# A change to a kernel

A Trainium2 kernel in raw Bass. Each change is traced through the code before it is run; then its result is given, and at the end why.

## The inputs

From the reference program:

~~~python
kernel_name = 'mk_metaformer_d4_conv_nhwc128_r4_2532b5'
~~~

The reference program's inputs, by name, type and shape:

~~~text
x: float32 [1, 128, 128, 32]
L0_conv_ln_in_w: float32 [32]
L0_conv_ln_in_b: float32 [32]
L0_conv_Wga: float32 [32, 32]
L0_conv_bga: float32 [32]
L0_conv_Wla: float32 [32, 32]
L0_conv_bla: float32 [32]
L0_conv_Wgb: float32 [32, 32]
L0_conv_bgb: float32 [32]
L0_conv_Wlb: float32 [32, 32]
L0_conv_blb: float32 [32]
L0_conv_ln_o_w: float32 [32]
L0_conv_ln_o_b: float32 [32]
L0_conv_Wgo: float32 [32, 32]
L0_conv_bgo: float32 [32]
L0_conv_Wlo: float32 [32, 32]
L0_conv_blo: float32 [32]
L0_ffn_gate_w: float32 [16, 32]
L0_ffn_gate_b: float32 [16]
L0_ffn_weight1: float32 [16, 33, 128]
L0_ffn_weight2: float32 [16, 129, 32]
L1_conv_mask: float32 [1, 128, 128]
L1_conv_w_ap: float32 [32, 32]
L1_conv_b_ap: float32 [32]
L1_conv_w_ag: float32 [32, 32]
L1_conv_b_ag: float32 [32]
L1_conv_w_bp: float32 [32, 32]
L1_conv_b_bp: float32 [32]
L1_conv_w_bg: float32 [32, 32]
L1_conv_b_bg: float32 [32]
L1_conv_w_g: float32 [32, 32]
L1_conv_b_g: float32 [32]
L1_conv_w_z: float32 [32, 32]
L1_conv_b_z: float32 [32]
L1_conv_ln_in_w: float32 [32]
L1_conv_ln_in_b: float32 [32]
L1_conv_ln_out_w: float32 [32]
L1_conv_ln_out_b: float32 [32]
L1_ffn_W: float32 [32, 32]
L1_ffn_V: float32 [32, 32]
L1_ffn_gamma: float32 [32]
L1_ffn_beta: float32 [32]
L2_conv_W: float32 [9, 32, 32]
L2_ffn_W: float32 [32, 32]
L2_ffn_V: float32 [32, 32]
L2_ffn_gamma: float32 [32]
L2_ffn_beta: float32 [32]
L3_conv_norm_g: float32 [32]
L3_conv_norm_b: float32 [32]
L3_conv_w1: float32 [32, 64]
L3_conv_b1: float32 [64]
L3_conv_w2: float32 [32, 64]
L3_conv_b2: float32 [64]
L3_conv_wg: float32 [32, 32]
L3_conv_bg: float32 [32]
L3_conv_onorm_g: float32 [32]
L3_conv_onorm_b: float32 [32]
L3_conv_wo: float32 [32, 32]
L3_conv_bo: float32 [32]
L3_ffn_router_w: float32 [32, 8]
L3_ffn_router_b: float32 [8]
L3_ffn_expert_w: float32 [8, 32, 32]
L3_ffn_expert_b: float32 [8, 32]
~~~

## The kernel

This version passes the check below. Parts that the changes do not touch are left out, as marked.

~~~python
from contextlib import ExitStack
import concourse.bass as bass
from concourse import mybir
from concourse.alu_op_type import AluOpType as ALU
F32 = mybir.dt.float32
I32 = mybir.dt.int32
BF16 = mybir.dt.bfloat16
ACT = mybir.ActivationFunctionType
AX = mybir.AxisListType
N = 128
C = 32
G, S = 4, 32
NC = N * C
GC = G * C
BANK = 512
Q = 8
LAG = 2
LOADS = 4
SQ = S // Q
# ... lines 20 to 25 left out
HALF_ROWS = G * C // 2
# ... lines 27 to 41 left out
EPS, EPS_C = 1e-5, 1e-6
TRIS = ("L0", "L1", "L3")
# ... lines 44 to 70 left out
class Stage:
    def __init__(self, name, src, dst, scratch, eps, e2):
        self.name, self.s, self.at = name, {}, {}
# ... lines 74 to 79 left out
        self.wbank = self.wcol = 0
def build(nc, x_d, par_d, row_d, mask_d, w1_d, w2_d, w2l_d, out_d):
    with ExitStack() as ctx:
        def sb(name, shape, dt=F32):
            return ctx.enter_context(nc.sbuf_tensor(name, shape, dt))
        def sem(name):
            return ctx.enter_context(nc.semaphore(name))
        XR = sb("x_rows", [N, NC])
        XC = sb("x_cols", [N, NC])
        Z = sb("z", [N, NC])
        SQR = sb("squares", [N, NC])
        ZT = sb("z_t", [GC, S, N])
        AB = sb("ab", [N, 2 * NC])
        BT = ZT
        GATE = sb("gate", [N, NC])
        SIG = sb("sig", [N, SLOTS, 2 * GC])
        TMP = sb("tmp", [N, 2, 2 * BANK])
        par = sb("par", [GC, NPAR])
        row = sb("row", [1, NROW])
# ... lines 99 to 104 stand in the diff
        e16 = sb("e16", [E0, SEG, E0])
        m4 = sb("m4", [N, G])
        m2 = sb("m2", [N, 2])
        m8 = sb("m8", [N, SEG])
        cent = sb("cent", [GC, GC])
        same32 = sb("same32", [N, G, C])
        same16 = sb("same16", [N, SEG, E0])
        shift = sb("shift", [N, N])
        eps = sb("eps", [N, 4])
# ... lines 114 to 120 stand in the diff
        lnb_at = {l: sb(f"lnb_at_{l}", [C, GC]) for l in TRIS}
        last = sb("last", [C, G, C])
        gate_cent = sb("gate_cent", [GC, E0])
        fold = sb("fold", [GC, GC])
        gw = sb("gw", [GC, 2, N])
        PSUM = ctx.enter_context(nc.psum_tensor("psum", [N, 8 * BANK], F32))
        def bank(b, cols=BANK, n=1):
            return PSUM[:, b * BANK:b * BANK + (n - 1) * BANK + cols]
        def blocks(t):
            return t[:, 0:NC].rearrange("p (g s c) -> p g s c", g=G, s=S)
        def pcol(name, rows=GC):
            a, n = PAR[name]
            return par[0:rows, a:a + n]
# ... lines 134 to 136 left out
        ABt = AB[:, :].rearrange("p (a c n) -> p a c n", a=2, c=C)
        x_in = [sem(f"x_in{q}") for q in range(LOADS)]
        par_first = sem("par_first")
        par_in = sem("par_in")
        out_stored = sem("out_stored")
        const_pool = sem("const_pool")
        const_dve = sem("const_dve")
        const_act = sem("const_act")
        X_LOADED = [[(x_in[q * LOADS // Q], 16 * G)] for q in range(Q)]
        families = {
# ... lines 147 to 156 stand in the diff
        }
        shared = {}
        def stage(name, kinds, own="", src=None, dst=None, scratch=None, eps=0, e2=0.0):
            L = Stage(name, src, dst, scratch, eps, e2)
            for kind in kinds.split():
                if kind not in shared:
                    shared[kind] = [0, {}]
                    for word in families[kind].split():
                        shared[kind][1][word.split(":")[0]] = sem(f"{kind}_{word.split(':')[0]}")
                before, sems = shared[kind]
# ... lines 167 to 176 left out
        t0 = stage("L0", "norm weights ones tri", "bt_ps bt_act bt_dve", src=XC, scratch=XR, eps=0, e2=EPS)
        f0 = stage("F0", "scale turn", "w_gate w_dve lg_ps lg_act pad best top neg cand_ps cand fin mk_ps mk sel exp esum tot_ps tot w wt_ps"
                   " wt_act wt_dve pool_ps pl plt_ps plt h_ps h o_ps outm_ps outm y_ps done", src=XC, eps=1, e2=0.0)
        t1 = stage("L1", "norm weights ones tri", src=XC, scratch=XR, eps=0, e2=EPS)
        r1 = stage("R1", "scale turn rec", "g_ps g_y0 g_y1 g_edge_ps g_edge g_turned", src=XC, eps=1, e2=0.0)
        v1 = stage("V1", "turn_x", src=XC, dst=XR)
        sc = stage("SC", "norm turn", "pads w_dve w_pool conv row0 row1 kept size chk chk_ps flag g_conv g_row0 g_row1 g_turned"
                   " y_ps done", src=XR, eps=2, e2=0.0)
        v2 = stage("V2", "turn_x", src=XR, dst=XC)
        r2 = stage("R2", "scale turn rec", "g_ps g_y0 g_y1 g_edge_ps g_edge g_turned", src=XC, eps=1, e2=0.0)
        t3 = stage("L3", "norm weights ones tri", src=XC, scratch=XR, eps=0, e2=EPS)
        f3 = stage("F3", "norm ones turn", "w_dve w_pe rank hot rt_ps top diff sg e_ps e_mul e_half e_last e_quart e_sum done", src=XC, eps=1, e2=0.0)
        x_done = lambda L: [(L.s["done"], L.at["done"] + S // 4)]
        x_chunks = lambda L: [[(L.s["done"], L.at["done"] + q + 1)] for q in range(Q)]
# ... lines 191 to 193 left out
        t1.ready = [[(f0.s["done"], min(2 * (q % 4) + 2 + SEGI * (q // 4), SEGI // 2))] for q in range(Q)]
        r1.ready = x_chunks(t1)
        v1.ready = x_done(r1)
        sc.ready = [turned(v1)] * Q
        v2.ready = x_done(sc)
        r2.ready = [turned(v2)] * Q
        t3.ready = x_chunks(r2)
        f3.ready = x_chunks(t3)
        for L in (t0, t1, t3, f3):
            L.function = ACT.Sigmoid
        f0.function = ACT.Exp
        f0.outputs_of, r1.outputs_of = t0, t1
        t3.banks_free = x_done(r2)
        f3.early_banks_free = [(t3.s["o_mul"], t3.at["o_mul"] + S // 4 - 2)]
        f3.banks_free = [(t3.s["o_mul"], t3.at["o_mul"] + S // 4)]
        def ln_parts():
            return [stats[:, k, :].rearrange("p (q s g) -> p q s g", q=Q, g=G) for k in (0, 3)]
        def ln_moment(q, k):
            return moments[:, q, :, k].rearrange("p (s g) -> p s g", g=G)
        def over_c(t):
            return t.unsqueeze(3).to_broadcast([N, SQ, G, C])
        def by_block(t):
            return t[:, 0:NC].rearrange("p (s g c) -> p s g c", g=G, s=S)
        LN_STEPS = Q + LAG
        def last_channel(L):
            return C - 1 if "one" in L.s else C
        def ln_dve_step(dve, L, u):
            X4 = by_block(L.src) if L is sc else blocks(L.src).rearrange("p g s c -> p s g c")
            Z4 = by_block(Z)
            STD, RSTD = ln_parts()
            q, before = u, u - 1
            if 0 <= q < Q:
                wait_all(dve, L.ready[q])
                for s in range(SQ):
                    for g in range(0, G, 2):
                        k = s * G + g
                        m = dve.bn_stats(moments[:, q, k:k + 2, :].rearrange("p k m -> p (k m)"),
                                         X4[:, SQ * q + s, g:g + 2, :].rearrange("p g c -> p c g"))
                m.then_inc(L.s["moments"], 1)
            if 0 <= before < Q:
                r, c = slice(SQ * before, SQ * u), last_channel(L)
                dve.wait_ge(L.s["std"], L.at["std"] + before + 1)
                dve.reciprocal(RSTD[:, before], STD[:, before]).then_inc(L.s["rstd"], 1)
                if "centred" not in L.s:
                    return
                dve.wait_ge(L.s["moments"], L.at["moments"] + before + 1)
                dve.tensor_tensor(Z4[:, r, :, 0:c], X4[:, r, :, 0:c],
                                  ln_moment(before, 1).unsqueeze(3).to_broadcast([N, SQ, G, c]), ALU.subtract)\
                    .then_inc(L.s["centred"], 1)
        def ln_act_step(act, L, u):
            STD, _ = ln_parts()
            q = u
            if 0 <= q < Q:
                act.wait_ge(L.s["moments"], L.at["moments"] + q + 1)
                act.activation(STD[:, q], ln_moment(q, 2), ACT.Sqrt, bias=eps[:, L.eps:L.eps + 1],
                               scale=(1.0 + L.e2) / C).then_inc(L.s["std"], 1)
                if q == Q - 1 and L.function is not None:
                    warm_table(act, L.function)
            q = u - LAG
            if 0 <= q < Q:
                act.wait_ge(L.s["zt_ps"], L.at["zt_ps"] + q + 1)
                dst = ZT[:, 4 * q:4 * q + 4, :]
                if L is sc:
                    dst = RIN[:, :, 4 * q:4 * q + 4].rearrange("p i n -> p n i")
                if L is r1 or L is r2:
                    dst = ZTIME[:, :, 4 * q:4 * q + 4].rearrange("p n s -> p s n")
                act.activation(dst, bank(q % 2).rearrange("p (s n) -> p s n", s=4), ACT.Copy).then_inc(L.s["zt"], 1)
        def ln_pool_step(pool, L, u):
            q = u - 1
            if 0 <= q < Q:
                Z4, r, c = by_block(Z), slice(SQ * q, SQ * (q + 1)), last_channel(L)
                if "centred" in L.s:
# ... lines 266 to 273 left out
                pool.tensor_tensor(Z4[:, r, :, 0:c], values[:, r, :, 0:c],
                                   RSTD[:, q].unsqueeze(3).to_broadcast([N, SQ, G, c]), ALU.mult).then_inc(L.s["z"], 1)
        def ln_dve(dve, L):
            for u in range(LN_STEPS):
                ln_dve_step(dve, L, u)
        def ln_act(act, L):
            warm_table(act, ACT.Sqrt)
            act.wait_ge(const_pool, POOL_CONSTS)
            for u in range(LN_STEPS):
                ln_act_step(act, L, u)
        def ln_pool(pool, L):
            for u in range(LN_STEPS):
# ... lines 286 to 293 left out
        def turn_pe(pe, L, b, src, ps="zt_ps", act="zt_act", dve="zt_dve"):
# ... lines 295 to 299 left out
        def turn_copy(eng, L, b, dst, done, ps="zt_ps"):
            eng.wait_ge(L.s[ps], L.at[ps] + b + 1)
            if b % 2:
                eng.tensor_copy(dst, bank(b % 2)).then_inc(L.s[done], 1)
            else:
                eng.activation(dst, bank(b % 2), ACT.Copy).then_inc(L.s[done], 1)
        AS_FREED = [6, 7, 2, 3, 4, 5]
        def wait_output_read(pe, L, b):
            T = L.outputs_of
            if T is not None and b % 2 == 0 and b < 6:
                pe.wait_ge(T.s["o_mul"], T.at["o_mul"] + S // 4 - 2 + b // 2)
        def block_of(t):
            return lambda s: t[:, s * GC:(s + 1) * GC]
        def turn_z_pe(pe, L, b):
# ... lines 314 to 318 left out
            for k in range(4):
                m = pe.transpose(bank(b % 2)[:, k * N:(k + 1) * N], block_of(Z)(4 * b + k), ident[:, :])
# ... lines 321 to 339 left out
        def consts_dve(dve):
            dve.wait_ge(const_pool, POOL_CONSTS)
            i3 = ident[:, :]
            dve.tensor_reduce(d32[:, :], i3.rearrange("p (g c) -> p c g", g=G), AX.X, ALU.add).then_inc(const_dve, 1)
            dve.tensor_reduce(m4[:, :], i3.rearrange("p (g c) -> p g c", g=G), AX.X, ALU.add).then_inc(const_dve, 1)
            dve.tensor_reduce(d16[:, :], i3.rearrange("p (s e) -> p e s", e=E0), AX.X, ALU.add).then_inc(const_dve, 1)
            dve.tensor_reduce(m8[:, :], i3.rearrange("p (s e) -> p s e", e=E0), AX.X, ALU.add).then_inc(const_dve, 1)
            dve.wait_ge(const_dve, 4)
            g_c = [N, G, C]
            dve.tensor_scalar(cent[:, :].rearrange("p (g c) -> p g c", g=G), m4[:, :].unsqueeze(2).to_broadcast(g_c),
                              -1.0 / C, None, ALU.mult).then_inc(const_dve, 1)
            dve.wait_ge(const_dve, 5)
            dve.tensor_tensor(cent[:, :], cent[:, :], ident[:, :], ALU.add).then_inc(const_dve, 1)
# ... lines 353 to 358 left out
            dve.wait_ge(const_dve, 10)
            dve.tensor_tensor(fold[:, :], fold[:, :], ident[:, :], ALU.add).then_inc(const_dve, 1)
            dve.tensor_tensor(m2[:, :], m4[:, 0:2], m4[:, 2:4], ALU.add).then_inc(const_dve, 1)
        def fold_biases(pe, out, w, b, lnb_at=None, w0=None):
            pe.matmul(out, fold[:, :], w, start=True, stop=False)
            if lnb_at is not None:
                pe.matmul(out, lnb_at, w0, start=False, stop=False)
            return pe.matmul(out, last[0:1, :, :], b, start=False, stop=True)
        def by_groups(w, k):
            shape = [GC, k, G, C]
# ... lines 369 to 374 stand in the diff
            dve.tensor_scalar(wotmp[l][:, GC:], pcol(f"{l}_wo"), pcol(f"{l}_low"), None, ALU.mult).then_inc(sm, 1)
            dve.tensor_scalar(lnb_at[l][:, :], last[:, :, :].rearrange("p g c -> p (g c)"), pcol(f"{l}_lnb", C), None,
                              ALU.mult).then_inc(sm, 1)
            dve.wait_ge(sm, L.at["w_half"] + 2)
            dve.tensor_tensor(wotmp[l][:, 0:GC].rearrange("p (g c) -> p g c", g=G),
                              wotmp[l][:, GC:].unsqueeze(1).to_broadcast([GC, G, C]),
                              m4[:, :].unsqueeze(2).to_broadcast([GC, G, C]), ALU.mult).then_inc(sm, 1)
        def tri_weights2_dve(dve, L):
            l, sm = L.name, L.s["w_dve"]
            dve.wait_ge(L.s["w_pe"], L.at["w_pe"] + 1)
            dve.wait_ge(const_dve, DVE_CONSTS)
# ... lines 386 to 393 stand in the diff
            l = L.name
            pe.wait_ge(const_dve, DVE_CONSTS)
            pe.wait_ge(L.s["w_half"], L.at["w_half"] + TRI_W)
            pe.matmul(bank(L.wbank)[:, 160:192], pcol(f"{l}_lob", C).to_broadcast([C, N]), pcol(f"{l}_wo", C),
                      start=True, stop=False)
            pe.matmul(bank(L.wbank)[:, 160:192], onesf[:, :], prow(f"{l}_bo"), start=False, stop=True)
            pe.matmul(bank(L.wbank)[:, 192:320], cent[:, :], wotmp[l][:, 0:GC], start=True, stop=True)
            if L is t0:
# ... lines 402 to 408 stand in the diff
        def slot(s):
            o = slot_bank(s) * BANK
            return PSUM[:, o:o + 2 * BANK].rearrange("p (h f) -> p h f", h=2)[:, :, 0:2 * 5 * C]\
                .rearrange("p h (g w) -> p h g w", g=2)
        def tri_pe(pe, L):
            l = L.name
            def project(s):
                pe.wait_ge(L.s["zt"], L.at["zt"] + (s // 4 + 1 if s < SLOTS - 1 else S // 4))
                if s >= SLOTS:
                    pe.wait_ge(L.s["lin"], L.at["lin"] + s - SLOTS + 1)
                for h in range(2):
                    rows = slice(h * HALF_ROWS, (h + 1) * HALF_ROWS)
                    m = pe.matmul(bank(slot_bank(s) + h, 2 * 5 * C), ZT[rows, s, :], wp[l][rows, :, :],
                                  start=True, stop=True)
                m.then_inc(L.s["proj"], 1)
            ahead = 4 if L.banks_free else 2
# ... lines 425 to 431 stand in the diff
            for s in range(SLOTS - 1, S):
                project(s)
            pe.wait_ge(L.s["lin"], L.at["lin"] + S)
            pe.wait_ge(L.s["zt"], L.at["zt"] + S // 4)
            lhs, rhs = ABt[:, 1], ABt[:, 0]
            if L is t0:
                lhs, rhs = BT, ABt[:, 0]
                for b in range(C // 4):
                    turn_pe(pe, L, b, lambda c: ABt[:, 1, c, :], "bt_ps", "bt_act", "bt_dve")
            for b in range(C // 4):
                if L is t0:
                    pe.wait_ge(L.s["bt_dve" if b % 2 else "bt_act"], L.at["bt_dve" if b % 2 else "bt_act"] + b // 2 + 1)
                if b >= 4:
                    pe.wait_ge(L.s["k_dve" if b % 2 else "k_act"], L.at["k_dve" if b % 2 else "k_act"] + b // 2 - 1)
                for k in range(4):
                    c = 4 * b + k
                    m = pe.matmul(bank(KB[b % 4])[:, k * N:(k + 1) * N], lhs[:, c, :], rhs[:, c, :],
                                  start=True, stop=True)
                m.then_inc(L.s["k_ps"], 1)
            def out_project(b):
                pe.wait_ge(L.s["kt"], L.at["kt"] + b + 1)
                if b >= 3:
                    pe.wait_ge(L.s["o_mul"], L.at["o_mul"] + b - 2)
# ... lines 455 to 461 stand in the diff
            pe.wait_ge(L.s["k_dve"], L.at["k_dve"] + 4)
            for b in range(S // 4):
                if b >= 2:
                    pe.wait_ge(L.s["kt"], L.at["kt"] + b - 1)
                for k in range(4):
                    m = pe.transpose(bank(b % 2)[:, k * N:(k + 1) * N], block_of(Z)(4 * b + k), ident[:, :])
                m.then_inc(L.s["kt_ps"], 1)
                if b >= 1:
                    out_project(b - 1)
# ... lines 471 to 477 stand in the diff
            src = bank(KB[b % 4]).rearrange("p (c g s) -> p c g s", c=4, g=G)
            if b % 2:
                eng.tensor_copy(out, src).then_inc(L.s["k_dve"], 1)
            else:
                eng.activation(out, src, ACT.Copy).then_inc(L.s["k_act"], 1)
        def tri_act(act, L, after):
            for s in range(S):
                act.wait_ge(L.s["proj"], L.at["proj"] + s + 1)
                act.activation(GATE[:, s * GC:(s + 1) * GC].rearrange("p (h g c) -> p h g c", h=2, g=2),
                               slot(s)[:, :, :, 4 * C:], ACT.Sigmoid).then_inc(L.s["gate"], 1)
                if s >= SLOTS:
                    act.wait_ge(L.s["lin"], L.at["lin"] + s - SLOTS + 1)
                act.activation(SIG[:, s % SLOTS, :].rearrange("p (h g w) -> p h g w", h=2, g=2),
                               slot(s)[:, :, :, 0:2 * C], ACT.Sigmoid).then_inc(L.s["sig"], 1)
            if L is t0:
                for b in range(0, C // 4, 2):
                    turn_copy(act, L, b, BT[:, 4 * b:4 * b + 4, :], "bt_act", "bt_ps")
# ... lines 495 to 516 stand in the diff
            return AB[:, :].rearrange("p (w g s) -> p g s w", g=G, s=S)[:, :, s, :]
        def gate_bias(eng, L, b):
            cols = slice(b * BANK, (b + 1) * BANK)
            eng.wait_ge(L.s["gate"], L.at["gate"] + 4 * b + 4)
            eng.tensor_tensor(L.scratch[:, cols].rearrange("p (n c) -> p n c", c=C),
                              GATE[:, cols].rearrange("p (n c) -> p n c", c=C),
                              bo[L.name][:, :].unsqueeze(1).to_broadcast([N, 16, C]), ALU.mult)\
                .then_inc(L.s["xg"], 1)
        def add_x(eng, L, b):
            x = L.scratch[:, b * BANK:(b + 1) * BANK].rearrange("p (s g c) -> p s g c", s=4, g=G)
            eng.wait_ge(L.s["xg"], L.at["xg"] + b + 1)
            eng.tensor_tensor(x, x, blocks(L.src)[:, :, 4 * b:4 * b + 4, :].rearrange("p g s c -> p s g c"), ALU.add)\
                .then_inc(L.s["xb"], 1)
        def masked_product(dve, s):
# ... lines 531 to 535 left out
            m.then_inc(t1.s["lin"], 1)
        def tri_dve(dve, L, after):
            for s in range(S):
                dve.wait_ge(L.s["sig"], L.at["sig"] + s + 1)
                sig = SIG[:, s % SLOTS, :].rearrange("p (h g w) -> p h g w", h=2, g=2)
                if L is t1:
# ... lines 542 to 545 left out
            if L is t0:
                for b in range(1, C // 4, 2):
                    turn_copy(dve, L, b, BT[:, 4 * b:4 * b + 4, :], "bt_dve", "bt_ps")
                    if b == 5:
                        tri_weights1_dve(dve, t1)
                tri_weights1_dve(dve, t3)
            for b in range(1, C // 4, 2):
                k_copy(dve, L, b)
                if L is t0 and b == 1:
                    rec_weights1_dve(dve, r1)
                if L is t0 and b == 3:
# ... lines 557 to 567 stand in the diff
            def out_gate(b):
                dve.wait_ge(L.s["o_rg"], L.at["o_rg"] + b + 1)
# ... lines 570 to 603 stand in the diff
                                       XB[:, b * BANK:(b + 1) * BANK].rearrange("p (s g c) -> p s g c", s=4, g=G),
                                       TMP[:, b % 2, 0:BANK].rearrange("p (s g c) -> p s g c", s=4, g=G), ALU.add)\
                        .then_inc(L.s["done"], 1)
                if after:
                    ln_pool_step(pool, after, t - TRI_LN)
        def turn_x_pe(pe, V):
            src = V.src[:, :].rearrange("p (n c) -> p c n", c=C)
            wait_all(pe, V.ready)
            for b in range(C // 4):
                if b >= 4:
                    pe.wait_ge(V.s["dve" if b % 2 else "act"], V.at["dve" if b % 2 else "act"] + b // 2 - 1)
                for k in range(4):
                    m = pe.transpose(bank(b % 4)[:, k * N:(k + 1) * N], src[:, 4 * b + k, :], ident[:, :])
                m.then_inc(V.s["ps"], 1)
        def turn_x_copy(eng, V, odd):
            dst = V.dst[:, :].rearrange("p (n c) -> p c n", c=C)
            for b in range(odd, C // 4, 2):
                eng.wait_ge(V.s["ps"], V.at["ps"] + b + 1)
                src = bank(b % 4).rearrange("p (c n) -> p c n", c=4)
                if odd:
                    eng.tensor_copy(dst[:, 4 * b:4 * b + 4, :], src).then_inc(V.s["dve"], 1)
                else:
                    eng.activation(dst[:, 4 * b:4 * b + 4, :], src, ACT.Copy).then_inc(V.s["act"], 1)
        LOG = AB[:, 0:SEGT + K0]
        REPL = AB[:, SEGT + K0:2 * (SEGT + K0)]
        PROB = SQR[:, 0:SEGT]
        WGT = SQR[:, SEGT:2 * SEGT]
# ... lines 631 to 643 left out
        def f0_weights_dve(dve):
            v = gw[:, :, :].rearrange("p q (b r e) -> p q b r e", b=G, r=2)
            dve.wait_ge(f0.s["w_gate"], f0.at["w_gate"] + 1)
            for q in range(2):
                dve.tensor_tensor(v[:, q, :, q, :], gate_cent[:, :].unsqueeze(1).to_broadcast([GC, G, E0]),
                                  m4[:, :].unsqueeze(2).to_broadcast([GC, G, E0]), ALU.mult).then_inc(f0.s["w_dve"], 1)
        def f0_pe(pe):
            L = f0
            pe.wait_ge(L.s["w_dve"], L.at["w_dve"] + 2)
            for b in range(-1, S // 4):
                if b + 1 < S // 4:
                    turn_z_pe(pe, L, b + 1)
                if b >= 0:
# ... lines 657 to 659 left out
                    m = pe.matmul(bank(AS_FREED[r]), gw[:, q, :], ZT[:, 4 * b:4 * b + 4, :], start=(q == 0), stop=(q == 1))
                    if q == 1:
                        m.then_inc(L.s["lg_ps"], 1)
            tri_weights_pe(pe, t1)
# ... lines 664 to 673 left out
            zi = Z[:, :].rearrange("p (r i g c) -> p i g r c", r=2, i=SEGI, g=G)
# ... lines 675 to 697 left out
            pe.wait_ge(L.s["plt"], L.at["plt"] + 1)
            pe.wait_ge(L.s["pad"], L.at["pad"] + 2)
            pe.wait_ge(par_in, PAR_LOADS)
            for e in range(E0):
                m = pe.matmul(bank(6)[:, 288 + e:289 + e], w1[:, e, :], hid[0:C + 1, 0, e:e + 1], start=True, stop=True)
            m.then_inc(L.s["h_ps"], 1)
            pe.wait_ge(L.s["h"], L.at["h"] + 1)
            for e in range(E0):
                m = pe.matmul(bank(6)[0:C, 320 + e:321 + e], w2[:, e, :], hid[:, 1, e:e + 1], start=True, stop=True)
            m.then_inc(L.s["o_ps"], 1)
# ... lines 708 to 714 stand in the diff
                    pe.wait_ge(L.s["done"], L.at["done"] + b - 3)
                for k in range(2):
                    i = 2 * b + k
                    m = pe.matmul(bank(2 + b % 4)[:, k * SEG * C:(k + 1) * SEG * C], WGT[:, i * N:(i + 1) * N],
                                  outm[:, :, :], start=True, stop=True)
                m.then_inc(L.s["y_ps"], 1)
        def f0_act(act):
            L = f0
            for b in range(4):
                act.wait_ge(L.s["lg_ps"], L.at["lg_ps"] + b + 1)
                act.activation(LOG[:, b * BANK:(b + 1) * BANK], bank(AS_FREED[b]), ACT.Identity, bias=pcol("gate_b"))\
# ... lines 726 to 743 left out
        def f0_dve(dve):
            L = f0
            for b in range(4):
                dve.wait_ge(L.s["lg_act"], L.at["lg_act"] + b + 1)
                dve.max(best[:, b * K0:(b + 1) * K0], LOG[:, b * BANK:(b + 1) * BANK]).then_inc(L.s["best"], 1)
# ... lines 749 to 770 left out
            dve.tensor_reduce(top[:, 1, :], seg.rearrange("p s k -> p k s"), AX.X, ALU.add).then_inc(L.s["sel"], 1)
            dve.wait_ge(L.s["sel"], L.at["sel"] + 1)
            dve.tensor_tensor(top[:, 2, :], top[:, 1, :], top[:, 0, :], ALU.mult).then_inc(L.s["sel"], 1)
            dve.tensor_scalar(top[:, 3, :], top[:, 1, :], -1.0, FAR, ALU.add, ALU.mult).then_inc(L.s["sel"], 1)
            dve.wait_ge(L.s["sel"], L.at["sel"] + 3)
            dve.tensor_tensor(top[:, 4, :], top[:, 2, :], top[:, 3, :], ALU.add).then_inc(L.s["sel"], 1)
# ... lines 777 to 781 left out
            for b in range(SEGI // 4):
                cols = slice(b * BANK, (b + 1) * BANK)
# ... lines 784 to 803 left out
            dve.tensor_reduce(pool32[:, :], PM.rearrange("p s c -> p c s"), AX.X, ALU.add).then_inc(L.s["pl"], 1)
            dve.wait_ge(L.s["pl"], L.at["pl"] + 2)
            dve.tensor_reduce(small[:, 7:8], pool32[:, :], AX.X, ALU.add).then_inc(L.s["pl"], 1)
# ... lines 807 to 811 left out
            dve.wait_ge(L.s["o_ps"], L.at["o_ps"] + 1)
            dve.tensor_tensor(o2[:, :, :], bank(6)[0:C, 320:320 + E0].unsqueeze(1).to_broadcast([C, SEG, E0]),
                              w2l[:, :].unsqueeze(1).to_broadcast([C, SEG, E0]), ALU.add).then_inc(L.s["plt"], 1)
# ... lines 815 to 819 left out
            for b in range(SEGI // 2):
                dve.wait_ge(L.s["y_ps"], L.at["y_ps"] + b + 1)
                for k in range(2):
                    x = xi[:, 2 * b + k]
                    i = dve.tensor_tensor(x, x, bank(2 + b % 4)[:, k * SEG * C:(k + 1) * SEG * C]
                                          .rearrange("p (s c) -> p s c", s=SEG), ALU.add)
                i.then_inc(L.s["done"], 1)
                if b % 2:
                    ln_dve_step(dve, t1, b // 2)
            for u in range(SEGI // 4, LN_STEPS):
                ln_dve_step(dve, t1, u)
# ... lines 831 to 842 left out
        for L in (r1, r2):
            rec_w[L.name] = {k: sb(f"{L.name}_{k}", [GC, GC]) for k in ("wbd", "wraw", "vt")}
            rec_w[L.name] |= {"wbn": wbn, "wbnt": wbnt}
        def rec_weights1_dve(dve, L):
# ... lines 847 to 849 left out
            dve.tensor_reduce(w_cent[:, 0:1], w, AX.X, ALU.add).then_inc(L.s["w_sum"], 1)
            dve.tensor_tensor(W["vt"][:, :].rearrange("p (g c) -> p g c", g=G),
                              pcol(f"{L.name}_VT").unsqueeze(1).to_broadcast(g_c), groups, ALU.mult).then_inc(L.s["w_half"], 1)
# ... lines 853 to 855 left out
            dve.scalar_tensor_tensor(out=W["wbd"][:, :].rearrange("p (g c) -> p g c", g=G),
                                     in0=w_cent[:, 1:].unsqueeze(1).to_broadcast(g_c), scalar=1.0 / C, in1=groups,
                                     op0=ALU.mult, op1=ALU.mult).then_inc(L.s["w_half"], 1)
        def rec_weights2_dve(dve, L):
            dve.wait_ge(L.s["w_pe"], L.at["w_pe"] + 1)
            dve.tensor_copy(rec_w[L.name]["wraw"][:, :], bank(L.wbank)[:, L.wcol:L.wcol + GC]).then_inc(L.s["w_dve"], 1)
        def rec_weights_pe(pe, L):
            pe.wait_ge(L.s["w_half"], L.at["w_half"] + 2)
            pe.transpose(bank(L.wbank)[:, L.wcol:L.wcol + GC], rec_w[L.name]["wbd"][:, :], ident[:, :])\
                .then_inc(L.s["w_pe"], 1)
        ZTIME = ZT[:, :, :].rearrange("p s f -> p (s f)").rearrange("p (n s) -> p n s", s=S)
# ... lines 867 to 872 left out
        def rec_pe(pe, L):
# ... lines 874 to 878 left out
            pe.wait_ge(L.s["w_dve"], L.at["w_dve"] + 1)
# ... lines 880 to 941 left out
            for b in range(4, S // 4):
                pe.wait_ge(L.s["done"], L.at["done"] + b - 3)
                turn_y(b).then_inc(L.s["y_ps"], 1)
        def rec_act(act, L):
            act.wait_ge(L.s["bnc"], L.at["bnc"] + 1)
            act.activation(mv[:, 6:7], mv[:, 5:6], ACT.Sqrt, bias=eps[:, 1:2]).then_inc(L.s["std1"], 1)
# ... lines 948 to 968 left out
        def rec_pool(pool, L):
            pool.wait_ge(L.s["z"], L.at["z"] + Q)
            for h in range(STREAMS):
                pool.memset(chunks(Y, CHUNK - WARM, h), 0.0).then_inc(L.s[f"step_y{h}"], 1)
        def set_flag(dve, L, differences, bound):
            dve.wait_ge(L.s["chk_ps"], L.at["chk_ps"] + 1)
            dve.tensor_reduce(flag_f[:, :], differences, AX.X, ALU.max).then_inc(L.s["flag"], 1)
            dve.wait_ge(L.s["flag"], L.at["flag"] + 1)
            dve.tensor_scalar(flag_i[:, :], flag_f[:, :], bound, None, ALU.is_gt).then_inc(L.s["flag"], 1)
        def rec_dve(dve, L, after):
            W = rec_w[L.name]
            for b in range(8):
                dve.wait_ge(L.s["wx_ps"], L.at["wx_ps"] + b + 1)
                dve.bn_stats(bns[:, b, :], bank(AS_FREED[b % 6])).then_inc(L.s["wx"], 1)
# ... lines 983 to 990 left out
            dve.tensor_tensor(mv[:, 4:5], mv[:, 3:4], mv[:, 1:2], ALU.add).then_inc(L.s["bn"], 1)
# ... lines 992 to 1016 left out
            dve.tensor_reduce(mv[:, 10:11], moved[:, :, :].rearrange("p b s -> p (b s)"), AX.X, ALU.max,
# ... lines 1018 to 1030 left out
            for b in range(1 + LN_STEPS if after else S // 4):
                if b < S // 4:
                    dve.wait_ge(L.s["y_ps"], L.at["y_ps"] + b + 1)
                    x = X4[:, :, 4 * b:4 * b + 4, :].rearrange("p g s c -> p s g c")
                    dve.tensor_tensor(x, x, bank(4 + b % 4).rearrange("p (s g c) -> p s g c", s=4, g=G), ALU.add)\
                        .then_inc(L.s["done"], 1)
                if after:
                    ln_dve_step(dve, after, b - 1)
# ... lines 1039 to 1046 left out
        def scan_weights_pool(pool):
            pool.memset(toep[:, :, :, :], 0.0).then_inc(sc.s["w_dve"], 1)
            pool.wait_ge(sc.s["w_dve"], sc.at["w_dve"] + 1)
# ... lines 1050 to 1062 left out
        def scan_pool(pool):
            L = sc
            pool.wait_ge(L.s["z"], L.at["z"] + Q)
# ... lines 1066 to 1071 left out
        def scan_pe(pe):
# ... lines 1073 to 1120 left out
            for b in range(4, NB // 4):
                pe.wait_ge(L.s["done"], L.at["done"] + b - 3)
                turn_rows(b).then_inc(L.s["y_ps"], 1)
        def scan_dve(dve):
            L = sc
            dve.wait_ge(L.s["zt"], L.at["zt"] + NB // 4)
            def row_step(off, h):
                return dve.scalar_tensor_tensor(
                    out=scan_rows(SCN[:, :, 1:1 + NB], off + 1, h),
                    in0=bank(2 + h, ROWS_S * NB).rearrange("p (k n) -> p k n", n=NB), scalar=0.0,
                    in1=scan_rows(RIN, off, h), op0=ALU.max, op1=ALU.add)
            for h in range(STREAMS):
                dve.wait_ge(L.s[f"row{h}"], L.at[f"row{h}"] + 1)
            for r, (first, steps, before) in enumerate(ROUNDS):
# ... lines 1135 to 1139 left out
                for k in range(steps):
# ... lines 1141 to 1143 left out
                    if r == 1 and k == 1:
                        dve.tensor_reduce(mv[:, 11:12], kept.rearrange("p k n -> p (k n)"), AX.X, ALU.max,
# ... lines 1146 to 1154 left out
            dve.tensor_reduce(mv[:, 10:11], differ, AX.X, ALU.max, apply_absolute_value=True).then_inc(L.s["chk"], 1)
# ... lines 1156 to 1168 left out
            for b in range(NB // 4):
                dve.wait_ge(L.s["y_ps"], L.at["y_ps"] + b + 1)
                x = XR[:, b * BANK:(b + 1) * BANK]
                dve.tensor_tensor(x, x, bank(4 + b % 4), ALU.add).then_inc(L.s["done"], 1)
# ... lines 1173 to 1177 left out
        M1, M2, DIF, W1S, W2S = (SQR[:, k * N:(k + 1) * N] for k in range(5))
# ... lines 1179 to 1184 left out
        HALVES = Z[:, :].rearrange("p (j e k f) -> p j e k f", j=4, e=E3 // 2, k=2)
        F3_LOGITS_READ = 6
        LOGITS = bank(6, n=2).rearrange("p (n e) -> p n e", e=E3)
        def f3_out(s):
            if s % 2:
                return PSUM[:, 4 * BANK:6 * BANK].rearrange("p (g e c) -> p e g c", g=G, e=E3)
            return PSUM[:, 0:G * BANK].rearrange("p (g f) -> p g f", g=G)[:, :, 0:E3 * C]\
                .rearrange("p g (e c) -> p e g c", e=E3)
        F3_COLS = E3 + E3 * C
        def f3_weights_pool(pool):
            for e in range(E3):
                pool.memset(rank[:, e:e + 1], float(E3 - e)).then_inc(f3.s["rank"], 1)
        def f3_weights_dve(dve):
            L = f3
            dve.wait_ge(L.s["w_pe"], L.at["w_pe"] + 1)
            src = bank(L.wbank)
            dve.tensor_tensor(wr[:, :, :], src[:, 0:E3].unsqueeze(1).to_broadcast([GC, G, E3]),
                              m4[:, :].unsqueeze(2).to_broadcast([GC, G, E3]), ALU.mult).then_inc(L.s["w_dve"], 1)
            dve.tensor_tensor(we[:, :, :], src[:, E3:F3_COLS].unsqueeze(1).to_broadcast([GC, 2, E3 * C]),
                              m2[:, :].unsqueeze(2).to_broadcast([GC, 2, E3 * C]), ALU.mult).then_inc(L.s["w_dve"], 1)
        def f3_weights_pe(pe):
            a, b = PAR["router"][0], ROW["router_b"][0]
            fold_biases(pe, bank(f3.wbank)[:, 0:F3_COLS], par[:, a:a + F3_COLS], row[0:1, b:b + F3_COLS])\
                .then_inc(f3.s["w_pe"], 1)
        def f3_pe(pe):
            L = f3
            pe.wait_ge(L.s["w_dve"], L.at["w_dve"] + 2)
            def route(b):
                pe.wait_ge(L.s["zt"], L.at["zt"] + b + 1)
                for s in range(4 * b, 4 * b + 4):
                    m = pe.matmul(bank(6 + s // 16)[:, s % 16 * G * E3:(s % 16 + 1) * G * E3], ZT[:, s, :], wr[:, :, :],
# ... lines 1216 to 1227 left out
            def expert(s):
                if s >= 2:
                    pe.wait_ge(L.s["e_mul"], L.at["e_mul"] + s - 1)
                if s % 2:
                    for q in range(2):
                        for h in range(2):
                            rows = slice(h * HALF_ROWS, (h + 1) * HALF_ROWS)
                            m = pe.matmul(bank(4 + h)[:, q * E3 * C:(q + 1) * E3 * C], ZT[rows, s, :], we[rows, q, :],
                                          start=True, stop=True)
                else:
                    for g in range(G):
                        rows = slice(g * C, (g + 1) * C)
                        m = pe.matmul(bank(g, E3 * C), ZT[rows, s, :], we[rows, g % 2, :], start=True, stop=True)
                m.then_inc(L.s["e_ps"], 1)
            def add_up(j):
# ... lines 1243 to 1249 left out
                if j >= 2:
                    pe.wait_ge(L.s["done"], L.at["done"] + j - 1)
# ... lines 1252 to 1263 left out
        def f3_act(act):
            L = f3
# ... lines 1266 to 1268 left out
        def f3_dve(dve):
            L = f3
            n = [0]
            sm = L.s["top"]
            def then(ins):
                n[0] += 1
                ins.then_inc(sm, 1)
                dve.wait_ge(sm, n[0])
# ... lines 1277 to 1281 left out
            def choose(logits, m, rm, hot, r, second=False):
                then(dve.tensor_reduce(m, logits, AX.X, ALU.max))
# ... lines 1284 to 1287 left out
                then(dve.tensor_reduce(rm, r, AX.X, ALU.max))
                then(dve.tensor_tensor(hot, r, per_e(rm), ALU.is_equal))
            choose(LOGITS, M1, R1M, RT[1], RANK1)
            then(dve.scalar_tensor_tensor(out=RT[2], in0=RT[1], scalar=-FAR, in1=LOGITS, op0=ALU.mult, op1=ALU.add))
# ... lines 1292 to 1295 left out
            then(dve.tensor_tensor(RT[4], RT[5], RT[3], ALU.add))
# ... lines 1297 to 1303 left out
            def add_pair(j):
                dve.wait_ge(L.s["e_sum"], L.at["e_sum"] + j + 1)
                dve.tensor_tensor(pair_x(j), pair_x(j), bank(6 + j % 2, 2 * GC).rearrange("p (s g c) -> p s g c", s=2, g=G),
                                  ALU.add).then_inc(L.s["done"], 1)
# ... lines 1308 to 1320 left out
        def half_sum(eng, s, done="e_half"):
            halves = WEIGHED[:, s % 4, :].rearrange("p (a e f) -> p a e f", a=2, f=GC)
            eng.tensor_tensor(HALVES[:, s // 2 % 4, :, s % 2, :], halves[:, 0], halves[:, 1], ALU.add)\
                .then_inc(f3.s[done], 1)
        def quarter_sum(eng, j, done="e_quart"):
            halves = HALVES[:, j % 4, :, 1, :]
            eng.tensor_tensor(halves[:, 0:2], halves[:, 0:2], halves[:, 2:4], ALU.add).then_inc(f3.s[done], 1)
        def f3_pool(pool):
            L = f3
# ... lines 1330 to 1339 left out
        for L, b, col in ((t0, 2, 0), (t1, 0, 0), (t3, 1, 0), (f3, 4, 0), (r1, 5, 0), (r2, 5, GC)):
            L.wbank, L.wcol = b, col
        def later_weights_pe(pe):
            tri_weights_pe(pe, t3)
            f3_weights_pe(pe)
            rec_weights_pe(pe, r1)
            rec_weights_pe(pe, r2)
        def later_weights_dve(dve):
            tri_weights2_dve(dve, t1)
            tri_weights2_dve(dve, t3)
            f3_weights_dve(dve)
            rec_weights2_dve(dve, r1)
            rec_weights2_dve(dve, r2)
        block = ctx.enter_context(nc.Block())
        @block.sync
        def _(sp):
# ... lines 1356 to 1368 left out
            for b in range(S // 4):
                sp.wait_ge(f3.s["done"], f3.at["done"] + 2 * b + 2)
# ... lines 1371 to 1374 left out
        def _(pool):
# ... lines 1376 to 1381 left out
            ln_pool(pool, t1)
            tri_pool(pool, t1, r1)
            rec_pool(pool, r1)
            ln_pool(pool, sc)
            scan_pool(pool)
            ln_pool(pool, r2)
            rec_pool(pool, r2)
            ln_pool(pool, t3)
            tri_pool(pool, t3, f3)
            f3_pool(pool)
        @block.scalar
        def _(act):
# ... lines 1394 to 1396 left out
            ln_act(act, t1)
            tri_act(act, t1, r1)
            rec_act(act, r1)
# ... lines 1400 to 1402 left out
            ln_act(act, r2)
            rec_act(act, r2)
            ln_act(act, t3)
            tri_act(act, t3, f3)
            f3_act(act)
        @block.vector
        def _(dve):
# ... lines 1410 to 1413 left out
            for u in range(1, LN_STEPS):
# ... lines 1415 to 1419 left out
            tri_dve(dve, t1, r1)
            rec_dve(dve, r1, None)
# ... lines 1422 to 1425 left out
            ln_dve(dve, r2)
            rec_dve(dve, r2, t3)
            tri_dve(dve, t3, f3)
            f3_dve(dve)
        @block.tensor
        def _(pe):
# ... lines 1432 to 1435 left out
            tri_pe(pe, t1)
            rec_pe(pe, r1)
# ... lines 1438 to 1440 left out
            rec_pe(pe, r2)
            tri_pe(pe, t3)
            f3_pe(pe)
def packed(inputs, np):
    def col(a, rows=N):
        a = np.asarray(a).reshape(-1, 1)
        return np.tile(a, (rows // a.shape[0], 1))
# ... lines 1448 to 1451 left out
    parts = [mat(np.concatenate([i[L0 + n] for n in ("Wga", "Wgb", "Wla", "Wlb", "Wgo")], 1)),
             mat(np.concatenate([i[L1 + n] for n in ("w_ag", "w_bg", "w_ap", "w_bp", "w_g")], 1)),
             mat(np.concatenate([i[L3 + n] for n in ("w2", "w1", "wg")], 1)),
             mat(i[L0 + "Wlo"]), mat(i[L1 + "w_z"]), mat(i[L3 + "wo"])]
# ... lines 1456 to 1460 left out
    for p in ("L1_ffn_", "L2_ffn_"):
        parts += [mat(i[p + "W"]), mat(np.asarray(i[p + "V"]).T), col(i[p + "gamma"]), col(i[p + "beta"])]
    parts += [mat(i[F3 + "router_w"]), mat(np.asarray(i[F3 + "expert_w"]).transpose(1, 0, 2).reshape(C, E3 * C))]
    par = np.concatenate(parts, 1)
    rows = [i[L0 + n] for n in ("bga", "bgb", "bla", "blb", "bgo")]
    rows += [i[L1 + n] for n in ("b_ag", "b_bg", "b_ap", "b_bp", "b_g")]
    rows += [i[L3 + n] for n in ("b2", "b1", "bg")] + [i[L0 + "blo"], i[L1 + "b_z"], i[L3 + "bo"]]
    rows += [i[F3 + "router_b"], np.asarray(i[F3 + "expert_b"]).reshape(-1)]
    row = np.concatenate([np.asarray(r) for r in rows])[None, :]
# ... lines 1470 to 1492 left out
~~~

## The check

Each version is built for the chip and then run in the instruction-level simulator with its race detector on. The run must end, and the outputs must be finite and agree with the reference within bounds. A version can fail by a data race, a semaphore race, a deadlock, NaN or inf, wrong values, a read of memory that it has not written, or a refusal by the build. The simulator fills memory that was never written with NaN and refuses most reads of bytes that still belong to an earlier tile.

## Change 1, to the kernel above

~~~diff
--- before.py
+++ after.py
@@ -99,6 +99,7 @@
         mask = sb("mask", [N, N])
         stats = sb("stats", [N, 4, N])
         moments = sb("moments", [N, Q, SQ * G, 3])
+        k_moments = sb("k_moments", [N, Q, SQ * G, 3])
         ident = sb("ident", [N, N])
         d32 = sb("d32", [N, C])
         d16 = sb("d16", [N, E0])
@@ -114,7 +115,7 @@
         onesf = sb("onesf", [1, N])
         warm_out = sb("warm_out", [1, 32])
         wp = {l: sb(f"wp_{l}", [GC, 2, 5 * C]) for l in TRIS}
-        wo = {l: sb(f"wo_{l}", [GC, 2, GC]) for l in TRIS}
+        wo = {l: sb(f"wo_{l}", [GC, GC]) for l in TRIS}
         bo = {l: sb(f"bo_{l}", [N, C]) for l in TRIS}
         scaled = {l: sb(f"scaled_{l}", [GC, 5 * C]) for l in TRIS}
         wotmp = {l: sb(f"wotmp_{l}", [GC, GC + C]) for l in TRIS}
@@ -147,10 +148,10 @@
             "norm": "moments:8 std:8 rstd:8 centred:8 z:8",
             "scale": "moments:8 std:8 rstd:8 z:8",
             "turn": "zt_ps:8 zt:8",
-            "weights": "w_half:4 w_dve:4 w_pe:1",
+            "weights": "w_half:4 w_dve:3 w_pe:1",
             "ones": "one:8",
             "tri": "zt_ps:8 zt:8 proj:32 sig:32 gate:32 lin:32 k_ps:8 k_act:4 k_dve:4 kt_ps:8 kt:8"
-                   " o_ps:8 o_sq:8 o_sum:8 o_std:8 o_rstd:8 o_rg:8 o_mul:8 xg:8 xb:8 done:8",
+                   " o_ps:8 o_mom:8 o_std:8 o_rstd:8 o_rg:8 o_mul:8 xg:8 xb:8 done:8",
             "turn_x": "ps:8 act:4 dve:4",
             "rec": "w_sum:1 w_cent:1 w_half:2 w_dve:1 w_pe:1 wx_ps:8 wx:8 bn:4 bnc:2 bn_ps:3 std1:1 bnw:5 step_ps:56 step_y0:29 step_y1:29 edge_ps:2"
                    " edge:3 chk:4 chk_ps:1 flag:2 y_ps:8 done:8",
@@ -369,6 +370,7 @@
             return w.rearrange("p (k c) -> p k c", k=k).unsqueeze(2).to_broadcast(shape), \
                 m4[:, :].unsqueeze(1).unsqueeze(3).to_broadcast(shape)
         TRI_W = 4
+        TRI_COPIES = 3
         def tri_weights1_dve(dve, L):
             l, sm = L.name, L.s["w_half"]
             dve.tensor_scalar(scaled[l][:, :], pcol(f"{l}_w"), pcol(f"{l}_lnw"), None, ALU.mult).then_inc(sm, 1)
@@ -386,8 +388,7 @@
             dve.tensor_tensor(wp[l][:, :, :], bank(L.wbank)[:, 0:5 * C].unsqueeze(1).to_broadcast([GC, 2, 5 * C]),
                               m2[:, :].unsqueeze(2).to_broadcast([GC, 2, 5 * C]), ALU.mult).then_inc(sm, 1)
             dve.tensor_copy(bo[l][:, :], bank(L.wbank)[:, 160:192]).then_inc(sm, 1)
-            dve.tensor_copy(wo[l][:, 0, :], bank(L.wbank)[:, 192:320]).then_inc(sm, 1)
-            dve.tensor_copy(wo[l][:, 1, :], cent[:, :]).then_inc(sm, 1)
+            dve.tensor_copy(wo[l][:, :], bank(L.wbank)[:, 192:320]).then_inc(sm, 1)
             if L is t0:
                 dve.tensor_copy(gate_cent[:, :], bank(L.wbank)[:, 320:320 + E0]).then_inc(f0.s["w_gate"], 1)
         def tri_weights_pe(pe, L):
@@ -402,7 +403,7 @@
                 pe.matmul(bank(L.wbank)[:, 320:320 + E0], cent[:, :], pcol("gate"), start=True, stop=True)
             fold_biases(pe, bank(L.wbank)[:, 0:5 * C], scaled[l][:, :], prow(f"{l}_b"), lnb_at[l][:, :], pcol(f"{l}_w", C))\
                 .then_inc(L.s["w_pe"], 1)
-        TRI_LN = 5
+        TRI_LN = 3
         KB = [2, 3, 4, 5]
         def slot_bank(s):
             return 2 * ((s + 1) % SLOTS)
@@ -425,7 +426,7 @@
             for b in range(S // 4):
                 turn_z_pe(pe, L, b)
                 if b == ahead:
-                    pe.wait_ge(L.s["w_dve"], L.at["w_dve"] + TRI_W)
+                    pe.wait_ge(L.s["w_dve"], L.at["w_dve"] + TRI_COPIES)
                     wait_all(pe, L.banks_free)
                 if ahead <= b < ahead + SLOTS - 1:
                     project(b - ahead)
@@ -455,7 +456,7 @@
                 for k in range(4):
                     for h in range(2):
                         rows = slice(h * HALF_ROWS, (h + 1) * HALF_ROWS)
-                        m = pe.matmul(o_bank(b)[:, h, k, :, :], ZT[rows, 4 * b + k, :], wo[l][rows, :, rows],
+                        m = pe.matmul(o_bank(b)[:, h, k, :], ZT[rows, 4 * b + k, :], wo[l][rows, rows],
                                       start=True, stop=True)
                 m.then_inc(L.s["o_ps"], 1)
             pe.wait_ge(L.s["k_act"], L.at["k_act"] + 4)
@@ -471,7 +472,8 @@
             out_project(S // 4 - 1)
         def o_bank(b):
             o = (2 + 2 * (b % 3)) * BANK
-            return PSUM[:, o:o + 2 * BANK].rearrange("p (h s w f) -> p h s w f", h=2, s=4, w=2)
+            return PSUM[:, o:o + 2 * BANK].rearrange("p (h f) -> p h f", h=2)[:, :, 0:4 * HALF_ROWS]\
+                .rearrange("p h (s f) -> p h s f", s=4)
         def k_copy(eng, L, b):
             eng.wait_ge(L.s["k_ps"], L.at["k_ps"] + b + 1)
             out = Z[:, :].rearrange("p (s g c) -> p c g s", g=G, c=C)[:, 4 * b:4 * b + 4]
@@ -495,22 +497,16 @@
             warm_table(act, ACT.Sqrt)
             for b in range(0, C // 4, 2):
                 k_copy(act, L, b)
-            def out_square(b):
-                act.wait_ge(L.s["o_ps"], L.at["o_ps"] + b + 1)
-                act.activation(SQR[:, b * BANK:(b + 1) * BANK].rearrange("p (s h f) -> p h s f", s=4, h=2),
-                               o_bank(b)[:, :, :, 1, :], ACT.Square).then_inc(L.s["o_sq"], 1)
             def out_deviation(b):
-                act.wait_ge(L.s["o_sum"], L.at["o_sum"] + b + 1)
-                act.activation(stats[:, 0, 16 * b:16 * b + 16], stats[:, 2, 16 * b:16 * b + 16], ACT.Sqrt,
+                act.wait_ge(L.s["o_mom"], L.at["o_mom"] + b + 1)
+                act.activation(stats[:, 0, 16 * b:16 * b + 16], k_moments[:, b, :, 2], ACT.Sqrt,
                                bias=eps[:, 1:2], scale=1.0 / C).then_inc(L.s["o_std"], 1)
-            for t in range(TRI_LN + LN_STEPS if after else S // 4 + 2):
+            for t in range(TRI_LN + LN_STEPS if after else S // 4 + 1):
                 if t < S // 4:
                     act.wait_ge(L.s["kt_ps"], L.at["kt_ps"] + t + 1)
                     act.activation(ZT[:, 4 * t:4 * t + 4, :], bank(t % 2), ACT.Copy).then_inc(L.s["kt"], 1)
-                if 1 <= t <= S // 4:
-                    out_square(t - 1)
-                if 2 <= t < S // 4 + 2:
-                    out_deviation(t - 2)
+                if 0 <= t < S // 4:
+                    out_deviation(t)
                 if after:
                     ln_act_step(act, after, t - TRI_LN)
         def to_ab(s):
@@ -557,11 +553,11 @@
                     rec_weights1_dve(dve, r2)
             if L is t0:
                 f0_weights_dve(dve)
-            def out_sum(b):
-                dve.wait_ge(L.s["o_sq"], L.at["o_sq"] + b + 1)
-                dve.tensor_reduce(stats[:, 2, 16 * b:16 * b + 16],
-                                  SQR[:, b * BANK:(b + 1) * BANK].rearrange("p (n c) -> p n c", c=C), AX.X, ALU.add)\
-                    .then_inc(L.s["o_sum"], 1)
+            def out_moments(b):
+                for n in range(0, SQ * G, 2):
+                    k = Z[:, b * BANK + n * C:b * BANK + (n + 2) * C].rearrange("p (g c) -> p c g", g=2)
+                    m = dve.bn_stats(k_moments[:, b, n:n + 2, :].rearrange("p k m -> p (k m)"), k)
+                m.then_inc(L.s["o_mom"], 1)
             def out_inverse(b):
                 dve.wait_ge(L.s["o_std"], L.at["o_std"] + b + 1)
                 dve.reciprocal(stats[:, 3, 16 * b:16 * b + 16], stats[:, 0, 16 * b:16 * b + 16]).then_inc(L.s["o_rstd"], 1)
@@ -570,34 +566,36 @@
                 if b >= 2:
                     dve.wait_ge(L.s["done"], L.at["done"] + b - 1)
                 dve.tensor_tensor(TMP[:, b % 2, 0:BANK].rearrange("p (s h f) -> p h s f", s=4, h=2),
-                                  o_bank(b)[:, :, :, 0, :],
+                                  o_bank(b),
                                   GATE[:, b * BANK:(b + 1) * BANK].rearrange("p (s h f) -> p h s f", s=4, h=2), ALU.mult)\
                     .then_inc(L.s["o_mul"], 1)
-            for t in range(TRI_LN + LN_STEPS if after else S // 4 + 4):
-                if 4 <= t < S // 4 + 4:
-                    out_gate(t - 4)
-                if 3 <= t < S // 4 + 3:
-                    out_inverse(t - 3)
+            dve.wait_ge(L.s["k_act"], L.at["k_act"] + 4)
+            dve.wait_ge(L.s["k_dve"], L.at["k_dve"] + 4)
+            for t in range(TRI_LN + LN_STEPS if after else S // 4 + 2):
                 if 2 <= t < S // 4 + 2:
-                    out_sum(t - 2)
+                    out_gate(t - 2)
+                if 1 <= t < S // 4 + 1:
+                    out_inverse(t - 1)
+                if 0 <= t < S // 4:
+                    out_moments(t)
                 if after:
                     ln_dve_step(dve, after, t - TRI_LN)
         def tri_pool(pool, L, after):
             X4 = blocks(L.src)
             XB = L.scratch
-            pool.wait_ge(L.s["w_dve"], L.at["w_dve"] + TRI_W)
+            pool.wait_ge(L.s["w_dve"], L.at["w_dve"] + TRI_COPIES)
             for b in range(S // 4):
                 gate_bias(pool, L, b)
                 add_x(pool, L, b)
             pool.wait_ge(L.s["xb"], L.at["xb"] + S // 4)
-            for t in range(TRI_LN + LN_STEPS if after else S // 4 + 4):
-                b = t - 3
+            for t in range(TRI_LN + LN_STEPS if after else S // 4 + 2):
+                b = t - 1
                 if 0 <= b < S // 4:
                     pool.wait_ge(L.s["o_rstd"], L.at["o_rstd"] + b + 1)
                     g = GATE[:, b * BANK:(b + 1) * BANK].rearrange("p (n c) -> p n c", c=C)
                     pool.tensor_tensor(g, g, stats[:, 3, 16 * b:16 * b + 16].unsqueeze(2).to_broadcast([N, 16, C]),
                                        ALU.mult).then_inc(L.s["o_rg"], 1)
-                b = t - 4
+                b = t - 2
                 if 0 <= b < S // 4:
                     pool.wait_ge(L.s["o_mul"], L.at["o_mul"] + b + 1)
                     pool.tensor_tensor(X4[:, :, 4 * b:4 * b + 4, :].rearrange("p g s c -> p s g c"),
@@ -708,7 +706,7 @@
             pe.wait_ge(L.s["plt"], L.at["plt"] + 2)
             pe.matmul(bank(6)[:, 352:352 + C], o2[:, :, :], ident[0:C, 0:C], start=True, stop=True).then_inc(L.s["outm_ps"], 1)
             pe.wait_ge(L.s["outm"], L.at["outm"] + 1)
-            for V, count in ((t1, TRI_W), (t3, TRI_W), (f3, 2), (r1, 1), (r2, 1)):
+            for V, count in ((t1, TRI_COPIES), (t3, TRI_COPIES), (f3, 2), (r1, 1), (r2, 1)):
                 pe.wait_ge(V.s["w_dve"], V.at["w_dve"] + count)
             for b in range(SEGI // 2):
                 if b >= 4:
~~~

### Trace

1. The hunks, in order.
 - `k_moments` [N, Q, SQ*G, 3] is added in SBUF.
 - `wo[l]` shrinks from [GC, 2, GC] to [GC, GC].
 - Family counts change: `w_dve` goes from 4 to 3, and `o_sq`/`o_sum` are replaced by `o_mom:8`.
 - `TRI_COPIES = 3` is added.
 - `tri_weights2_dve` makes one `wo` copy and no copy of `cent`.
 - `TRI_LN` goes from 5 to 3.
 - PE waits on `w_dve` use `TRI_COPIES`.
 - The `out_project` matmul writes only the projection, and `o_bank` becomes a 4-D view p h s f.
 - `tri_act` loses `out_square`, and `out_deviation(t)` reads `k_moments` after `o_mom`.
 - `tri_dve` replaces `out_sum` by `out_moments` on Z, reads `o_bank(b)` in `out_gate`, adds waits on `k_act`/`k_dve`, and takes shorter lags.
 - `tri_pool` waits for `TRI_COPIES`, with lags 1 and 2.
 - `f0_pe` waits for `TRI_COPIES`.

2. Space. `k_moments` costs 8*16*3*4 = 1536 bytes per partition. `wo` gives back 128*4 = 512 bytes for each of three layers, also 1536. Growth is zero.

3. `w_dve` count. The increments left in `tri_weights2_dve` are `wp`, `bo` and `wo`, which makes 3. The family says 3, and the waits in `tri_pe`, `tri_pool` and `f0_pe` use `TRI_COPIES` = 3. `TRI_W` = 4 remains for `w_half`, whose family is still 4. Consistent.

4. Shapes of the projection. `wo[l][rows, rows]` is [64, 64], and lhsT `ZT[rows, 4*b+k, :]` is [64, 128], so the output is [128, 64]. `o_bank(b)[:, h, k, :]` takes columns 64k to 64k+63 of bank 2+2*(b%3)+h. Four of these fill 256 of 512 columns, inside one bank. In `out_gate`, `o_bank(b)` is p h s f = [128, 2, 4, 64], the same as GATE's view and TMP's. Each matmul has start and stop set, so no accumulation crosses the bank's bits. Legal.

5. Values of the new variance. `out_moments(b)` takes pairs of 32-channel groups of Z interleaved "p c g", the layout `ln_dve_step` uses for `moments`. Index 2 goes to Sqrt with scale 1/C and bias `eps[:, 1:2]`, matching the LN use of `ln_moment(q, 2)` with e2 = 0. Z columns b*512 to b*512+511 are 16 groups (s, g), matching `stats[:, ., 16*b:16*b+16]`. The group order agrees with GATE's "(n c)" view.

6. Who writes Z before `out_moments(0)`? `k_copy` on ScalarE increments `k_act` 4 times, and on VectorE `k_dve` 4 times. The added lines `dve.wait_ge(L.s["k_act"], L.at["k_act"] + 4)` and the `k_dve` one precede the loop. All of Z is written and ordered, and the same-engine copies are covered too.

7. Do the new lags deadlock?
 - t=0: VectorE does moments(0). ScalarE does kt(0) after `kt_ps` 1, then deviation(0) after `o_mom` 1.
 - t=1: VectorE runs inverse(0) after `o_std` 1, then moments(1). Pool runs gate scaling 0 after `o_rstd` 1.
 - t=2: VectorE runs out_gate(0) after `o_rg` 1.
 - PE at b=4 issues out_project(3), which waits for `o_mul` 1, from t=2 on VectorE. ScalarE reaches `kt_ps` 5 before that, since those transposes precede out_project(3).
 - t=7: inverse(6) needs `o_std` 7, hence `kt_ps` 7; before transposes 6, PE passed out_project(4), which needs `o_mul` 2. Already met.
 - t=9: out_gate(7) needs `o_rg` 8, which follows `o_rstd` 8 from t=8.
 No cycle.

8. Does `TRI_LN` = 3 break the following norm? `ln_dve_step` at t waits for `done` of chunk t-3, counting t-2. Pool produces that at its iteration t-1, after `o_mul` t-2 from VectorE iteration t-1. No block. The norm rewrites `stats[:, 0]` and `stats[:, 3]` of chunk q only after `done` q+1, by which time Pool's read of that chunk's reciprocal is finished. The next norm's write of Z chunk q comes after `out_moments(q)` on VectorE. Closed.

9. The removed block carried waits. `out_square(b)` held `act.wait_ge(L.s["o_ps"], L.at["o_ps"] + b + 1)`. The old path was `o_ps`, `o_sq`, `o_sum`, `o_std`, `o_rstd`, `o_rg`, then out_gate. Which line now orders the matmuls of out_project(b) before `out_gate(b)` reads `o_bank(b)`? The lines of `out_gate` are `dve.wait_ge(L.s["o_rg"], L.at["o_rg"] + b + 1)`, for b >= 2 a wait on `done` b-1, and then the `tensor_tensor`. None names `o_ps`.

10. Could it be implied? `o_rg` 1 comes from `o_rstd` 1, from `o_std` 1, from ScalarE's deviation(0). Before that ScalarE did kt(0) after `kt_ps` 1, which is PE's transposes of b=0. out_project(0) comes later on PE: after the transposes of b=1 and after `kt` 1. So the chain reaches only what precedes out_project(0). A `kt_ps` of 3 would cover out_project(0), because PE issues it before the transposes of b=2 and matmuls complete in order. ScalarE sees that value at t=2, so the first signal to carry it to VectorE is `o_std` 3. VectorE waits for that in out_inverse(2), at t=3, after out_gate(0) at t=2.

11. Middle and last trips. out_gate(4) at t=6 has seen `o_std` 5 from inverse(4), hence `kt_ps` 5, issued just before out_project(3); out_project(4) is uncovered. The `done` 3 wait reaches only VectorE's earlier gates. out_gate(7) at t=9 has seen `o_std` 8, hence `kt_ps` 8; out_project(7) follows the whole PE loop and is also uncovered. Every b is open.

12. What the read meets. Banks 2 and 3 held K products from the `KB` matmuls, so the bytes are written and finite, not NaN. PE's write and VectorE's read touch the same bank and quadrants, which the Trainium skill's PSUM page says must be guarded by semaphore. The `o_ps` increment still exists but no printed consumer of the triangle's `o_ps` remains.

13. Weighing. Space, counts, shapes, variance and lags close. The projection read by `out_gate` has lost its only wait on the PE in all three triangle layers, first in L0 at b=0. Stale values are a possible consequence, but the unordered pair exists on every schedule and the race detector should meet it first. The forecast is a data race on the PSUM output banks.

Verdict before the run: it fails with a data race (chance of passing: 4 in 100).

### Result

The version failed with a data race.

~~~text
PsumBankConflict: PSUM bank conflict (core 0): DVE READ(psum) and the earlier PE WRITE(psum) both use PSUM bank 2, partitions 0-31, and nothing orders them: the earlier instruction is PE instruction #182 and engine DVE is only synchronized with PE instructions through #171.
Prior Instruction I-4458 :  PE Matmult out=[dt.float32@psum_set+1216:[[4096, 128], [1, 64]]] in=[dt.float32@wo_L0_set:[[128, 64], [1, 64]], dt.float32@z_t_set+384:[[4096, 64], [1, 128]]] start_tensor_calc=True stop_tensor_calc=True tile_size=(64, 128) tile_position=(0, 0) 
Current Instruction I-2190 : DVE TensorTensor wait:S[tri_o_rg]>=1 out=[dt.float32@tmp_set:[[2048, 128], [64, 2], [128, 4], [1, 64]]] in=[dt.float32@psum_set+1024:[[4096, 128], [512, 2], [1, 256]], dt.float32@gate_set:[[4096, 128], [64, 2], [128, 4], [1, 64]]] op=AluOpType.mult  update:S[tri_o_mul]++1
~~~

## Trying a fix

Steps 9 to 11 found this. DVE I-2190, waiting only `tri_o_rg`>=1, reads bank 2, which the earlier PE #182 (I-4458) writes, and nothing orders them; DVE knows PE through #171. `out_gate` needs `o_ps`. Step 8 missed a second fault: `TRI_LN = 3` makes ScalarE await `zt_ps` before copying `kt` 7 and 8.

~~~diff
--- before.py
+++ after.py
@@ -404,5 +404,5 @@
             fold_biases(pe, bank(L.wbank)[:, 0:5 * C], scaled[l][:, :], prow(f"{l}_b"), lnb_at[l][:, :], pcol(f"{l}_w", C))\
                 .then_inc(L.s["w_pe"], 1)
-        TRI_LN = 3
+        TRI_LN = 5
         KB = [2, 3, 4, 5]
         def slot_bank(s):
@@ -564,4 +564,5 @@
             def out_gate(b):
                 dve.wait_ge(L.s["o_rg"], L.at["o_rg"] + b + 1)
+                dve.wait_ge(L.s["o_ps"], L.at["o_ps"] + b + 1)
                 if b >= 2:
                     dve.wait_ge(L.s["done"], L.at["done"] + b - 1)
~~~

Waiting for `o_ps` b+1 orders all eight matmuls before each gate; `out_project(b)` needs only `kt` b+1 and `o_mul` b-2, both earlier. At `TRI_LN` 3, ScalarE at t=5 would await the next norm's `zt_ps`, although PE issues it only after `kt` 8. Restoring 5 puts that wait at t=7, after `kt(7)` and `out_deviation(7)`. The new variance path and short output lags stay. Space is unchanged; left-out lines are the remaining risk. Chance of passing: 87 in 100.

The patched version passed the check.

The run confirms that both edits together pass, though the version was not run on a chip. The `o_ps` wait cures the race in all three triangle layers by this one shared line. `TRI_LN = 5` gives up the shorter offset to the next norm; the short output lags stay. No run tested it alone, so the deadlock rests on reading, and for L0 on a guess at left-out calls.

## Why change 1 failed

Two engines that use one PSUM bank and quadrant must be ordered; the message and the Trainium skill's PSUM page both say so. Before the change, the `o_ps` wait in `out_square` led through `o_sq`, `o_sum`, `o_std`, `o_rstd` and `o_rg` to `out_gate`.

The second fault, which no run showed, has its own rule: an engine works in order, so a wait must not stand before work that its own signal needs.

A chip could be harmed by the race too: that page measures colliding reads returning wrong data with `PSUM_COLLISION`, and in `out_gate(0)` an early read could take old K products. The failing version was not run on a chip.

The trace in hindsight. The forecast of a data race was right. Steps 9 and 10 decided it, and they hold.

Step 7, "No cycle", is false. With `TRI_LN` = 3 and `LAG` = 2, ScalarE at t=5 waits for the next stage's `zt_ps`. For t1 and r1, `rec_pe` follows `tri_pe`, whose `out_project(6)` needs `kt` 7 from ScalarE's t=6: a deadlock (likely, not run). Originally 5 + 2 put that wait at t=7, after kt(7). Step 8, "No block", is false for the same reason; it traced VectorE and Pool, not ScalarE. Step 13 carries the omission on. Step 11's "Every b is open" goes too far for the last two gates of t1. There VectorE at t=7 waits for the next stage's `std` 4, which ScalarE gives only at t=6, behind that same `zt_ps` wait and so after `out_project(7)`. `out_gate(6)` and `out_gate(7)` would be ordered, but they are never reached because of the likely deadlock. The gates before them are open.

The patched version lacks this, because `TRI_LN = 5` restores t=7.

To carry over. When a change removes a stage that reads a PSUM result, find which remaining wait orders the other readers of that bank after the matmuls. When it shortens a pipeline offset, recompute on each in-order queue where the next stage's waits fall.
